# A change to a kernel

A Trainium2 kernel in Tile for eight cores. Each change is traced through the code before it is run; then its result is given, and at the end why.

## The inputs

The reference program's inputs, by name, type and shape, before any split over the cores:

~~~text
x: bfloat16 [2708, 512]
adj: bfloat16 [2708, 2708]
L1_gnn_Wks: bfloat16 [8, 512, 64]
L1_gnn_Wqs: bfloat16 [8, 512, 64]
L1_gnn_Wvs: bfloat16 [8, 512, 64]
L1_gnn_Wo: bfloat16 [8, 64, 512]
L2_gnn_W1: bfloat16 [512, 512]
L2_gnn_b1: bfloat16 [512]
L2_gnn_W3: bfloat16 [512, 512]
L2_gnn_b3: bfloat16 [512]
L2_gnn_Wf: bfloat16 [512, 512]
L2_gnn_bf: bfloat16 [512]
L3_gnn_W: bfloat16 [512, 512]
L3_gnn_b: bfloat16 [512]
~~~

## The kernel

This version passes the check below.

~~~python
from concourse import mybir
import concourse.bass as bass
from concourse.masks import make_identity
A = mybir.ActivationFunctionType
O = mybir.AluOpType
X = mybir.AxisListType
BF = mybir.dt.bfloat16
F32 = mybir.dt.float32
N = 2708
D = 512
T3 = 3
R = 339
NC = 8
P = 115
QO = (0, 112, 224)
QW = (112, 112, 115)
NB = 22
TB = ((0, 7), (7, 14), (14, 22))
CP = 352
NE = 5
W2 = NC * CP
RP = 340
GRP = [list(range(8))]
ET = mybir.EngineType
SUM_MIN, SUM_MAX = 1e-30, 1e30
SYNC = mybir.DependencyInfo(mybir.DependencyClass.Sync, mybir.DependencyReason.DATA)
def input_shard_spec():
    return {}
def kernel(tc, ins, outs):
    with tc.sbuf_pool(name="sb", bufs=1) as sb, tc.psum_pool(name="ps", bufs=2) as pp:
        with tc.manual_schedule(engines={ET.PE, ET.Activation, ET.DVE, ET.Pool}):
            good, redo = body(tc, ins, outs, sb, pp)
        with tc.If(good < 128):
            redo()
def body(tc, ins, outs, sb, pp):
    nc = tc.nc
    out = outs[0]
    x, adj = ins["x"], ins["adj"]
    pid_s = nc.sync.partition_id()
    start_s = nc.sync.snap((pid_s >> 1) * 677 + (pid_s % 2) * 338).with_bounds(min_val=0, max_val=N - R)
    pid_v = nc.vector.partition_id()
    xo = sb.tile([P, T3, D], BF, name="xo")
    adjn = sb.tile([P, T3, W2], BF, name="adjn", tag="big")
    def cols(t):
        return slice(QO[t], QO[t] + QW[t])
    def zero_pads(flat):
        v = flat.rearrange("p (k c) -> p k c", c=2 * CP)
        nc.gpsimd.memset(v[:, :, R : CP + 1], 0.0)
        nc.gpsimd.memset(v[:, :, CP + R : 2 * CP], 0.0)
    def load_adj(dst, t):
        rows = adj[bass.ds(start_s + QO[t], P), :].rearrange("p (k c) -> p k c", k=4)
        dst = dst.rearrange("p (k c) -> p k c", k=4)
        return [
            nc.sync.dma_start(out=dst[:, :, 0:R], in_=rows[:, :, 0:R]),
            nc.sync.dma_start(out=dst[:, :, CP + 1 : CP + R], in_=rows[:, :, R : 2 * R - 1]),
        ]
    for t in range(T3):
        xr = x[bass.ds(start_s + QO[t], QW[t]), :]
        nc.sync.dma_start(out=xo[: QW[t], t, :], in_=xr)
    for t in range(T3):
        zero_pads(adjn[:, t, :])
    for t in range(2):
        load_adj(adjn[:, t, :], t)
    ones = sb.tile([128, 512], BF, name="ones")
    nc.vector.memset(ones[:], 1.0)
    ident = sb.tile([128, 128], BF, name="ident")
    make_identity(nc, ident[:])
    mhalf = sb.tile([P, 8], F32, name="mhalf")
    nc.vector.memset(mhalf[:], -0.5)
    act0 = sb.tile([P, 8], F32, name="act0")
    HW = 4 * P
    emall = sb.tile([128, NE, 2 * HW + 16], BF, name="em")
    em = [emall[:, i, :] for i in range(NE)]
    vx = [sb.tile([128, 4, 132], BF, name=f"vx{q}") for q in range(T3)]
    kT = sb.tile([128, T3, 4, 128], BF, name="kT")
    rec = sb.tile([P, T3, NC], F32, name="rec")
    rdeg0 = sb.tile([P, T3], F32, name="rdeg0")
    nc.gpsimd.memset(rec[:], 1.0)
    nc.gpsimd.memset(rdeg0[:], 1.0)
    for v in vx:
        nc.gpsimd.memset(v[:], 1.0)
    nc.gpsimd.memset(kT[:, 2], 0.0)
    nc.scalar.activation(act0[:], mhalf[:], A.Exp)
    def s_tile():
        return pp.tile([128, 2, 512], F32, name="s_ps", tag="s")
    def m_tile(k, shape=None, dt=F32):
        return pp.tile(shape or [128, 512], dt, name=f"m{k}_ps", tag=f"m{k}", bufs=1)
    def c_tile(shape=None, dt=F32):
        return pp.tile(shape or [128, 512], dt, name="c_ps", tag="c")
    warm = m_tile(0)
    def keep_warm(n, first=False):
        for i in range(n):
            nc.tensor.matmul(warm[:, 8:512], ones[:, 0:128], ones[:, 0:504], start=first and i == 0, stop=True, skip_group_check=True)
    keep_warm(14, True)
    h = [sb.tile([128, D], BF, name=f"h{q}") for q in range(T3)]
    nc.gpsimd.memset(h[2][96:128, :], 0.0)
    mv = sb.tile([P, T3, 2], F32, name="mv")
    rstd = sb.tile([P, T3, 2], F32, name="rstd")
    def ln_stats(src, t, shift=True):
        w = QW[t]
        st = sb.tile([P, 6], F32, name="st", tag="st", bufs=3)
        nc.vector.bn_stats(st[:w], src[:w, t, :])
        nc.vector.bn_aggr(mv[:w, t, :], st[:w])
        nc.vector.tensor_scalar(mv[:w, t, 1:2], mv[:w, t, 1:2], 1e-5, None, O.add)
        nc.gpsimd.tensor_tensor(rstd[:w, t, 0:1], mv[:w, t, 1:2], mhalf[:w, 0:1], O.pow)
        if shift:
            nc.gpsimd.tensor_scalar(rstd[:w, t, 1:2], mv[:w, t, 0:1], rstd[:w, t, 0:1], -1.0, O.mult, O.mult)
    def ln_dve(src, t):
        w = QW[t]
        nc.vector.tensor_scalar(h[t][:w], src[:w, t, :], mv[:w, t, 0:1], rstd[:w, t, 0:1], O.subtract, O.mult)
    def ln_act(src, t):
        w = QW[t]
        return nc.scalar.activation(h[t][:w], src[:w, t, :], A.Relu, bias=rstd[:w, t, 1:2], scale=rstd[:w, t, 0:1])
    def send(cc, k, dst, src, repeat="R p f -> S p R f"):
        inc = cc.remote_dma_broadcast_einops(dst, src, remote_sem=cc.sems[k], repeat=repeat)
        cc.wait_inc(cc.sems[k], inc, acquire=[dst])
    ROWS = "R b i f -> S (R i) b f"
    def nrows(q):
        return 16 * (TB[q][1] - TB[q][0])
    def send_rows(cc, q, dst, halves=(2,)):
        b0, b1 = TB[q]
        cuts = (b0, b0 + 4, b1) if q in halves else (b0, b1)
        for i in range(len(cuts) - 1):
            rows = h[q][16 * (cuts[i] - b0) : 16 * (cuts[i + 1] - b0), :]
            send(cc, q + i, dst[:, cuts[i] : cuts[i + 1], :], rows.rearrange_multi_partition("(b i) f -> b i f", i=16), ROWS)
    g1 = sb.tile([128, NB, D], BF, name="g1")
    g2 = sb.tile([128, NC * T3 * 528], BF, name="g2")
    vall = g2[:, 0 : NB * 528].rearrange("p (b c) -> p b c", b=NB)
    g2y = vall[:, :, 0:D]
    g2o = g2[:].rearrange("p (r t f) -> p r t f", r=NC, t=T3)
    maskn = sb.tile([128, T3, W2], BF, name="maskn")
    incT = sb.tile([128, NB, RP], BF, name="incT")
    adjT = sb.tile([128, NB, RP], BF, name="adjT")
    cnt = sb.tile([P, T3], F32, name="cnt")
    sv = sb.tile([P, T3], F32, name="sv")
    dsv = sb.tile([P, T3, P], BF, name="dsv")
    def count(t):
        nc.vector.tensor_scalar(maskn[:P, t, :], adjp[:, t, :], 0.0, 0.0, O.is_gt, O.add, accum_out=cnt[:, t : t + 1])
        nc.gpsimd.tensor_scalar(sv[:, t : t + 1], cnt[:, t : t + 1], 1e-24, None, O.max)
        nc.gpsimd.tensor_tensor(sv[:, t : t + 1], sv[:, t : t + 1], mhalf[:, 0:1], O.pow)
    def diag_s(t):
        nc.vector.tensor_scalar(dsv[:, t, :], ident[:P, :P], sv[:, t : t + 1], None, O.mult)
    adjp = sb.tile([P, T3, W2], BF, name="adjp", tag="late")
    def perm(t):
        nc.vector.tensor_copy(adjp[:, t, :].rearrange("p (b r i) -> p b r i", b=NB, r=NC), adjn[:, t, :].rearrange("p (r b i) -> p b r i", b=NB, r=NC))
    def key_block(rows, b):
        return rows[:, 128 * b : 128 * b + 128]
    slots = {}
    def tr_evict(k, dstT, eng):
        q, g = k // 3, k % 3
        tl = slots[k]
        cp = nc.scalar.copy if eng == "A" else nc.vector.tensor_copy
        w = QW[q]
        if g < 2:
            d = dstT[:, 8 * g : 8 * g + 8, cols(q)].rearrange("p (a b) c -> p a b c", a=2)
            cp(d, tl[:, :, 0 : 4 * w].rearrange("p a (b c) -> p a b c", b=4))
        else:
            for a, n in ((0, 4), (1, 2)):
                b0 = 8 * g + 4 * a
                cp(dstT[:, b0 : b0 + n, cols(q)], tl[a][:, 0 : n * w].rearrange("p (b c) -> p b c", b=n))
    def tr_mm(k, with_mask):
        q, g = k // 3, k % 3
        tl = slots[k]
        w = QW[q]
        for i in range(8 if g < 2 else 6):
            bank = tl[:, i // 4, :] if g < 2 else tl[i // 4]
            o = bank[:, (i % 4) * w : (i % 4 + 1) * w]
            if with_mask:
                nc.tensor.matmul(o, key_block(maskn[:w, q, :], 8 * g + i), dsv[:w, q, :w], start=False, stop=True, skip_group_check=True)
            else:
                nc.tensor.matmul(o, key_block(adjp[:w, q, :], 8 * g + i), ident[:w, :w], start=(i % 4 == 0), stop=True, skip_group_check=True)
    def tr_adj(k, eng):
        slots[k] = s_tile() if k % 3 < 2 else [c_tile(), c_tile()]
        tr_mm(k, False)
        tr_evict(k, adjT, eng)
    def tr_inc(k, eng):
        tr_mm(k, True)
        tr_evict(k, incT, eng)
    x1 = sb.tile([P, T3, D], F32, name="x1")
    rs = sb.tile([P, T3], F32, name="rs")
    svb = sb.tile([P, T3], BF, name="svb")
    def row_sum(t):
        scratch = maskn[:P, 2, :] if t == 2 else emall[:P].rearrange("p n c -> p (n c)")[:, 0:W2]
        nc.scalar.activation(scratch, adjp[:, t, :], A.Copy, accum_out=rs[:, t : t + 1])
    def row_degree(t):
        nc.gpsimd.tensor_scalar(svb[:, t : t + 1], sv[:, t : t + 1], 1.0, None, O.mult)
        nc.gpsimd.tensor_scalar(sv[:, t : t + 1], svb[:, t : t + 1], 1.0, None, O.mult)
        nc.gpsimd.tensor_scalar(rdeg0[:, t : t + 1], cnt[:, t : t + 1], sv[:, t : t + 1], rs[:, t : t + 1], O.mult, O.add)
    lasts = []
    with tc.collective(replica_groups=GRP, shared_outs=[g1[:]], sems=3) as cc:
        for t in range(T3):
            ln_stats(xo, t)
        for t in range(T3):
            lasts.append(ln_act(xo, t))
            send_rows(cc, t, g1, ())
        perm(0)
        count(0)
        tr_adj(0, "A")
        tr_adj(1, "A")
        keep_warm(4)
        perm(1)
        diag_s(0)
        tr_inc(0, "A")
        count(1)
        nc.gpsimd.memset(emall[:, :, 6 * P - 18 :], 0.0)
        tr_adj(2, "D")
        tr_inc(1, "A")
        row_sum(0)
        row_degree(0)
        tr_inc(2, "D")
        diag_s(1)
    def wdma(out_, in_, after):
        d = nc.sync.dma_start(out=out_, in_=in_)
        tc.add_manual_dep(d.ins, after.ins.name, SYNC, reason="loads behind the gathers")
    def load_wh(name, ap):
        w = sb.tile([128, 4, NC, 64], BF, name=name)
        for c in range(4):
            wdma(w[:, c], ap.rearrange("h (p c) k -> c p h k", c=4)[c], last_h)
        return w
    last_h = lasts[-1]
    wk = load_wh("wk", ins["L1_gnn_Wks"])
    for d in load_adj(adjn[:, 2, :], 2):
        tc.add_manual_dep(d.ins, last_h.ins.name, SYNC, reason="loads behind the gathers")
    wv = sb.tile([128, NC, 4, 64], BF, name="wv")
    wdma(wv[:].rearrange("p h c k -> p h (c k)"), ins["L1_gnn_Wvs"].rearrange("h (p c) k -> p h (c k)", c=4), last_h)
    wq = load_wh("wq", ins["L1_gnn_Wqs"])
    def late_weights(after):
        bvec = sb.tile([128, 2, 4], BF, name="bvec")
        brow = sb.tile([1, 2, D], BF, name="brow")
        b13 = sb.tile([128, 2, 4], F32, name="b13")
        ws = []
        aps = (
            ("wo", ins["L1_gnn_Wo"].rearrange("h k f -> (h k) f")),
            ("w1", ins["L2_gnn_W1"]), ("w3", ins["L2_gnn_W3"]), ("wf", ins["L2_gnn_Wf"]), ("wl", ins["L3_gnn_W"]),
        )
        late = sb.tile([128, len(aps), 4, D], BF, name="late", tag="late")
        for i, (name, ap) in enumerate(aps):
            w = late[:, i]
            wdma(w, ap.rearrange("(c p) f -> p c f", p=128), after)
            ws.append(w)
            if i == 0:
                wdma(bvec[:, 0, :], ins["L2_gnn_b1"].rearrange("(c p) -> p c", p=128), after)
                wdma(bvec[:, 1, :], ins["L2_gnn_b3"].rearrange("(c p) -> p c", p=128), after)
                wdma(brow[:, 0, :], ins["L2_gnn_bf"].rearrange("(o f) -> o f", o=1), after)
                wdma(brow[:, 1, :], ins["L3_gnn_b"].rearrange("(o f) -> o f", o=1), after)
        return ws, bvec, brow, b13
    mrow = sb.tile([P, T3], F32, name="mrow")
    dm = sb.tile([P, T3, P], BF, name="dm")
    dz = sb.tile([128, RP], BF, name="dz")
    id16 = sb.tile([128, 16], BF, name="id16")
    mb = sb.tile([128, RP], BF, name="mb")
    zb = sb.tile([128, RP], BF, name="zb")
    f0 = sb.tile([P, W2 // 2], BF, name="f0", tag="e0", bufs=1)
    f1 = sb.tile([P, T3, W2 // 4], BF, name="f1", tag="th", bufs=1)
    def tie_rows(t):
        hw = W2 // 4
        v = f1[:, t, :]
        nc.vector.tensor_tensor(f0[:], adjp[:, t, 0 : W2 // 2], adjp[:, t, W2 // 2 :], O.max)
        nc.vector.tensor_tensor(v, f0[:, 0:hw], f0[:, hw:], O.max)
        nc.vector.tensor_tensor(v[:, 0:352], v[:, 0:352], v[:, 352:704], O.max)
        nc.vector.tensor_tensor(v[:, 0:176], v[:, 0:176], v[:, 176:352], O.max)
        nc.vector.tensor_reduce(mrow[:, t : t + 1], v[:, 0:176], X.X, O.max)
        nc.vector.tensor_scalar(mrow[:, t : t + 1], mrow[:, t : t + 1], 1.0, None, O.max)
        nc.vector.tensor_scalar(dm[:, t, :], ident[:P, :P], mrow[:, t : t + 1], None, O.mult)
    def tie_id():
        nc.vector.tensor_copy(id16[:], ident[:, bass.ds(nc.vector.snap(pid_v * 16), 16)])
    def tie_bcast(ts, k):
        pm = m_tile(k)
        for t in ts:
            nc.tensor.matmul(pm[:, cols(t)], ones[: QW[t], 0:128], dm[: QW[t], t, : QW[t]], start=(t == ts[0]), stop=True, skip_group_check=True)
        c = slice(QO[ts[0]], QO[ts[-1]] + QW[ts[-1]])
        nc.vector.tensor_copy(mb[:, c], pm[:, c])
        nc.vector.tensor_scalar(zb[:, c], mb[:, c], 1.0, None, O.is_equal)
        c = slice(c.start, c.stop - c.stop % 16)
        v = [z[:, c].rearrange("p (b i) -> p b i", i=16) for z in (dz, zb)]
        nc.vector.tensor_tensor(v[0], v[1], id16[:].unsqueeze(1).to_broadcast([128, (c.stop - c.start) // 16, 16]), O.mult)
        if ts[-1] == 2:
            nc.vector.tensor_tensor(dz[:, 336:R], zb[:, 336:R], id16[:, 0:3], O.mult)
    flatm = maskn[:].rearrange("p t f -> p (t f)")
    tT = [flatm[:, NB * QO[q] : NB * (QO[q] + QW[q])].rearrange("p (b c) -> p b c", b=NB) for q in range(T3)]
    def tie_mask(q, t):
        w, (b0, b1) = QW[q], TB[t]
        nc.vector.tensor_tensor(
            tT[q][:, b0:b1], adjT[:, b0:b1, cols(q)], mb[:, cols(q)].unsqueeze(1).to_broadcast([128, b1 - b0, w]), O.is_equal
        )
        if t == q:
            base = NB * QO[q] + b0 * w
            blk = flatm[:, base : base + 7 * (w + 16)].rearrange("p (b c) -> p b c", b=7)[:, :, 0:16]
            nc.vector.tensor_tensor(blk, blk, dz[:, QO[q] : QO[q] + 112].rearrange("p (b i) -> p b i", i=16), O.max)
            if q == 2:
                blk = tT[q][:, NB - 1, 112:115]
                nc.vector.tensor_tensor(blk, blk, dz[:, 336:R], O.max)
    qT = sb.tile([128, T3, 4, P], BF, name="qT")
    kall = sb.tile([128, T3, 4, NC * 128], BF, name="kall", tag="big")
    def rows_T(src, w, k, relu=False):
        pt = m_tile(k, [128, 4, 256], BF)
        hT = sb.tile([128, 4, P], BF, name="hT", tag="hT", bufs=2)
        for c in range(4):
            part = src[:, c::4] if relu else src[:, c * 128 : (c + 1) * 128]
            nc.tensor.matmul(pt[:, c, 0:w], part, ident[:w, :w], is_transpose=True, start=True, stop=True)
        if relu:
            nc.vector.tensor_scalar(hT[:, :, 0:w], pt[:, :, 0:w], 0.0, None, O.max)
        else:
            nc.vector.tensor_copy(hT[:, :, 0:w], pt[:, :, 0:w])
        return hT[:, :, 0:w]
    def l0_part(ps, q, a, b):
        for i in range(a, b):
            nc.tensor.matmul(ps[: QW[q], :], incT[:, i, cols(q)], g1[:, i, :], start=(i == 0), stop=(i == NB - 1))
    x1_keep = nc.dram_tensor("x1_keep", [P, T3, D], F32).ap()
    def l0_fin(ps, q):
        w = QW[q]
        nc.vector.reciprocal(rdeg0[:w, q : q + 1], rdeg0[:w, q : q + 1])
        nc.vector.scalar_tensor_tensor(x1[:w, q, :], ps[:w, :], rdeg0[:w, q : q + 1], xo[:w, q, :], O.mult, O.add)
        nc.sync.dma_start(out=x1_keep[:w, q, :], in_=x1[:w, q, :])
        ln_stats(x1, q, False)
    def proj_T(w, hT, k, done, cuts=(1,)):
        pk = m_tile(k)
        n = hT.shape[2]
        for j in range(4):
            for c in range(4):
                nc.tensor.matmul(
                    pk[:, j * n : (j + 1) * n], w[:, c, 2 * j : 2 * j + 2, :].rearrange("p h k -> p (h k)"), hT[:, c, :],
                    start=(c == 0 and j == 0), stop=(c == 3), skip_group_check=True,
                )
            if j in cuts:
                yield
        done(pk[:, 0 : 4 * n].rearrange("p (j q) -> p j q", j=4))
        yield
    def project(cc, q, ks, with_z=True):
        w = QW[q]
        hT = rows_T(h[q][:w], w, ks[0], True)
        yield
        def k_done(pk):
            n = nrows(q)
            kv = kT[:, q, :, 0:n].rearrange("p j (i b) -> p j b i", i=16)
            nc.vector.tensor_copy(kv[:, :, 0:7], pk[:, :, 0:112].rearrange("p j (b i) -> p j b i", b=7))
            if w > 112:
                nc.vector.tensor_copy(kv[:, :, 7, 0 : w - 112], pk[:, :, 112:w])
            send(cc, 2 * q, kall[:, q, :, 0 : NC * n].rearrange("p j (r c) -> p j r c", r=NC), kT[:, q, :, 0:n], "R p j f -> S p j R f")
        yield from proj_T(wk, hT, ks[1], k_done)
        pv = m_tile(ks[2])
        for c in range(4):
            nc.tensor.matmul(pv[:w, :], hT[:, c, :], wv[:, :, c, :], start=(c == 0), stop=(c == 3))
            if c == 1:
                yield
        (nc.vector.tensor_copy if q else nc.scalar.copy)(
            vx[q][:w, :, 0:130].rearrange("p j (h k) -> p j h k", h=2)[:, :, :, 0:64],
            pv[:w, :].rearrange("p (j h k) -> p j h k", j=4, h=2),
        )
        send(cc, 2 * q + 1, vall[:, TB[q][0] : TB[q][1], :], vx[q][: nrows(q)].rearrange("p j c -> p (j c)").rearrange_multi_partition("(b i) f -> b i f", i=16), ROWS)
        yield
        def q_done(pq):
            if not with_z:
                nc.vector.tensor_copy(qT[:, q, :, 0:w], pq)
                return
            nc.vector.tensor_tensor(qT[:, q, :, 0:w], pq, zb[:, cols(q)].unsqueeze(1).to_broadcast([128, 4, w]), O.mult)
        yield from proj_T(wq, hT, ks[3], q_done, (0, 1, 2) if q else (1,))
    def run(g, n):
        for _ in range(n):
            next(g)
    SEGS = ((0, (0, 1)), (1, (0, 1, 2)), (0, (2,)), (2, (0, 1, 2)))
    units = [(q, t, j, hf, g) for g, (q, ts) in enumerate(SEGS) for t in ts for j in range(4) for hf in range(2)]
    sps, accs = {}, {}
    def unit(u):
        q, t, j, hf, _ = units[u]
        b0, b1 = TB[t]
        return q, t, j, range(b0 + 4 * hf, min(b0 + 4 * hf + 4, b1)), QW[q]
    def qk(u):
        if u >= len(units):
            return
        q, t, j, blocks, w = unit(u)
        sp = sps[u] = s_tile()
        for i, b in enumerate(blocks):
            b0, b1 = TB[t]
            nb = b1 - b0
            for hh in range(2):
                nc.tensor.matmul(
                    sp[:, hh, i * w : (i + 1) * w],
                    kall[hh * 64 : hh * 64 + 64, t, j, b - b0 : b - b0 + 127 * nb + 1 : nb], qT[hh * 64 : hh * 64 + 64, q, j, 0:w],
                    start=(i == 0), stop=True, skip_group_check=True,
                )
    def soft(u):
        q, t, j, blocks, w = unit(u)
        n = len(blocks) * w
        e = sb.tile([128, 2 * HW], BF, name="e", tag="e", bufs=3)
        ev = e[:, 0 : 2 * n].rearrange("p (a b) -> p a b", a=2)
        m = em[u % NE]
        a = nc.scalar.activation(ev, sps.pop(u)[:, :, 0:n], A.Exp, scale=0.125)
        mask = tT[q][:, blocks[0] : blocks[-1] + 1, :].rearrange("p r c -> p (r c)").unsqueeze(1).to_broadcast([128, 2, n])
        nc.vector.tensor_tensor(m[:, 0 : 2 * n].rearrange("p (a b) -> p a b", a=2), ev, mask, O.mult)
        return a
    def av(u):
        q, t, j, blocks, w = unit(u)
        g = units[u][4]
        if g not in accs:
            accs[g] = [c_tile(), c_tile()]
        first, last = TB[SEGS[g][1][0]][0], TB[SEGS[g][1][-1]][1] - 1
        for hh in range(2):
            a = accs[g][(2 * j + hh) // 4]
            col = ((2 * j + hh) % 4) * 65
            for i, b in enumerate(blocks):
                c0 = (hh * len(blocks) + i) * w
                nc.tensor.matmul(
                    a[:, col : col + 65], em[u % NE][:, c0 : c0 + 128], vall[:, b, j * 132 + hh * 65 : j * 132 + hh * 65 + 65],
                    start=(col == 0 and b == first), stop=(b == last), skip_group_check=True,
                )
    spill = sb.tile([P, NC, 65], F32, name="spill", tag="e0", bufs=1)
    def put_aside(g):
        w = QW[SEGS[g][0]]
        for i in range(2):
            nc.vector.tensor_copy(spill[:w, 4 * i : 4 * i + 4].rearrange("p h k -> p (h k)"), accs[g][i][:w, 0:260])
    def attn_out(cc, q, acc, on_act, aside=False):
        w = QW[q]
        oq = sb.tile([P, NC, 64], BF, name="oq", tag="oq", bufs=1)
        for i in range(2):
            v = acc[i][:w, 0:260].rearrange("p (h k) -> p h k", h=4)
            if aside:
                sp = spill[:w, 4 * i : 4 * i + 4]
                nc.vector.tensor_tensor(sp, sp, v, O.add)
                v = sp
            r = rec[:w, q, 4 * i : 4 * i + 4]
            nc.vector.reciprocal(r, v[:, :, 64])
            nc.vector.tensor_tensor(oq[:w, 4 * i : 4 * i + 4], v[:, :, 0:64], r.unsqueeze(2).to_broadcast([w, 4, 64]), O.mult)
            if not on_act:
                yield
        spread = 0 if on_act else 1
        yield
        for _ in range(spread):
            yield
        oT = rows_T(oq[:w].rearrange("p h k -> p (h k)"), w, 0)
        yield
        for _ in range(spread):
            yield
        po = m_tile(1)
        for j in range(4):
            nc.tensor.matmul(po[:w, :], oT[:, j, :], wo[:, j, :], start=(j == 0), stop=(j == 3))
            if j == 1 and spread:
                yield
        for _ in range(spread):
            yield
        nc.vector.tensor_tensor(x1[:w, q, :], po[:w, :], x1[:w, q, :], O.add)
        for _ in range(2 * spread):
            yield
        ln_stats(x1, q)
        for _ in range(2 * spread):
            yield
        if on_act:
            ln_act(x1, q)
        else:
            hp = sb.tile([P, D], BF, name="hp", tag="hp", bufs=1)
            nc.vector.tensor_scalar(hp[:w], x1[:w, q, :], rstd[:w, q, 0:1], rstd[:w, q, 1:2], O.mult, O.add)
            yield
            nc.vector.tensor_scalar(h[q][:w], hp[:w], 0.0, None, O.max)
        if cc is not None:
            send_rows(cc, q, g1)
    def step(u):
        a = soft(u)
        qk(u + 2)
        if u > 1:
            av(u - 2)
        return a
    ORDER = [(0, 0), (1, 0), (2, 0), (0, 1), (0, 2), (1, 1), (1, 2), (2, 1), (2, 2)]
    HEAD = 4
    class Agg:
        def __init__(self, gsrc, aT, live, order=ORDER, head=HEAD):
            self.gsrc, self.aT, self.live = gsrc, aT, live
            two, one = s_tile(), s_tile()
            self.acc = [b[:, 0 : 4 * w].rearrange("p (f c) -> p f c", f=4) for b, w in zip((two[:, 0, :], one[:, 0, :], two[:, 1, :]), QW)]
            self.tail = order[head:]
            self.blocks(order[:head], None)
        def rest(self, chain, pre=()):
            self.live = list(pre)
            self.blocks(self.tail, chain)
            return self.live
        def blocks(self, order, chain):
            for q, t in order:
                for half in range(2):
                    b0, b1 = TB[t]
                    for b in range(b0, b0 + 4) if half == 0 else range(b0 + 4, b1):
                        for f in range(4):
                            nc.tensor.matmul(
                                self.acc[q][:, f, :], self.gsrc[:, b, f * 128 : (f + 1) * 128], self.aT[:, b, cols(q)],
                                start=(f == 0 and b == 0), stop=(b == NB - 1), skip_group_check=True,
                            )
                    for g in self.live:
                        next(g, None)
                if t == 2:
                    self.live.append(chain(q, self.acc[q]))
                    next(self.live[-1])
            if chain is None:
                drain(self.live)
    def drain(live):
        for _ in range(12):
            for g in live:
                next(g, None)
    acc0 = m_tile(1)
    l0_part(acc0, 0, 0, 7)
    tr_adj(3, "A")
    tr_adj(4, "A")
    tr_adj(5, "D")
    tie_rows(0)
    tie_id()
    l0_part(acc0, 0, 7, 14)
    tr_inc(3, "A")
    tr_inc(4, "A")
    tr_inc(5, "D")
    l0_part(acc0, 0, 14, 22)
    row_sum(1)
    row_degree(1)
    l0_fin(acc0, 0)
    acc1 = c_tile()
    l0_part(acc1, 1, 0, 11)
    ln_dve(x1, 0)
    with tc.collective(replica_groups=GRP, shared_outs=[kall[:], g2[:]], sems=6) as cc:
        pr0 = project(cc, 0, (0, 0, 0, 0))
        run(pr0, 1)
        perm(2)
        l0_part(acc1, 1, 11, 12)
        run(pr0, 2)
        tr_adj(6, "A")
        tr_adj(7, "A")
        tie_bcast((0,), 1)
        count(2)
        l0_part(acc1, 1, 12, 16)
        run(pr0, 2)
        diag_s(2)
        tr_inc(6, "A")
        tr_inc(7, "A")
        run(pr0, 2)
        tie_mask(0, 0)
        l0_part(acc1, 1, 16, 22)
        qk(0)
        qk(1)
        l0_fin(acc1, 1)
        tr_adj(8, "D")
        acc2 = m_tile(1)
        pr1 = project(cc, 1, (0, 0, 0, 0))
        pr2 = project(cc, 2, (0, 1, 0, 1))
        done = 0
        for u in range(18):
            step(u)
            if u == 0:
                ln_dve(x1, 1)
            if u == 1:
                tr_inc(8, "D")
            n = {1: 2, 2: 3, 3: 3, 4: 2, 5: 4}.get(u, 0)
            if u == 4:
                run(pr1, 1)
                tie_mask(0, 1)
            if u == 5:
                run(pr1, 2)
            l0_part(acc2, 2, done, done + n)
            done += n
            if u == 5:
                run(pr1, 2)
                l0_part(acc2, 2, done, NB)
            if u == 6:
                tie_rows(1)
            if u == 7:
                row_sum(2)
                row_degree(2)
                tie_bcast((1,), 0)
                l0_fin(acc2, 2)
            if u in (8, 9, 10, 11):
                run(pr1, 1)
            if u == 9:
                ln_dve(x1, 2)
            if u == 11:
                tie_mask(1, 0)
            if u == 12:
                tie_rows(2)
            if 13 <= u < 18:
                run(pr2, 1)
            if u == 17:
                put_aside(0)
    with tc.collective(replica_groups=GRP, shared_outs=[g1[:]], sems=4) as cc:
        hooks = []
        for u in range(18, len(units)):
            a = step(u)
            if u == 18:
                tie_bcast((2,), 0)
            if u == 22:
                (wo, w1, w3, wf, wl), bvec, brow, b13 = late_weights(a)
            if u == 41:
                hooks.append(attn_out(cc, 1, accs[1], False))
            if u == 49:
                hooks.append(attn_out(cc, 0, accs[2], False, True))
            for g in hooks:
                next(g, None)
            if u in (35, 36, 37, 38):
                run(pr2, 1)
            if u in (19, 22, 25, 28, 31, 34):
                tie_mask(*{19: (1, 1), 22: (1, 2), 25: (0, 2), 28: (2, 0), 31: (2, 1), 34: (2, 2)}[u])
            if u == 36:
                nc.vector.tensor_copy(b13[:], bvec[:])
        av(len(units) - 2)
        av(len(units) - 1)
        last = attn_out(cc, 2, accs[3], True)
        next(last)
        ag = Agg(g1, adjT, [last])
    def ev4(tgt, bias=None):
        g = sb.tile([128, 4, P], BF, name="gT", tag="gT", bufs=2)
        g = g[:, :, 0 : tgt.shape[2]]
        if bias is None:
            nc.vector.tensor_copy(g[:, 0:2, :], tgt[:, 0:2, :])
            nc.scalar.copy(g[:, 2:4, :], tgt[:, 2:4, :])
            return g
        for f in range(4):
            if f % 2:
                nc.scalar.activation(g[:, f, :], tgt[:, f, :], A.Relu, bias=b13[:, bias, f : f + 1])
            else:
                nc.vector.tensor_scalar(g[:, f, :], tgt[:, f, :], b13[:, bias, f : f + 1], 0.0, O.add, O.max)
        return g
    def rows_mm(g, w, k, extra=()):
        py = m_tile(k)
        n, m = w.shape[2], g.shape[2]
        for c in range(4):
            nc.tensor.matmul(py[:m, 0:n], g[:, c, :], w[:, c, :], start=(c == 0), stop=(c == 3 and not extra))
        for i, (l, r) in enumerate(extra):
            nc.tensor.matmul(py[:m, 0:n], l[:, :m], r, start=False, stop=(i == len(extra) - 1))
        return py[:m, 0:n]
    ccol = sb.tile([128, NB + 1], F32, name="ccol")
    call = sb.tile([128, NC, NB + 1], F32, name="call")
    safe = sb.tile([P, 2, T3 * NC], F32, name="safe")
    safeb = sb.tile([128, 1], BF, name="safeb")
    nsafe = sb.tile([1, 1], mybir.dt.int32, name="nsafe")
    csum = sb.tile([128, NB], F32, name="csum")
    sel = sb.tile([128, 8, 16], F32, name="sel")
    blk8 = sb.tile([128, 8], F32, name="blk8")
    cown = sb.tile([P, NB], F32, name="cown")
    rdeg = sb.tile([P, T3], F32, name="rdeg")
    flg = sb.tile([128, 2], F32, name="flg")
    dup = sb.tile([128, 1], F32, name="dup")
    bb = sb.tile([P, D], BF, name="bb")
    cdr = sb.tile([P, T3], F32, name="cdr")
    nc.gpsimd.memset(flg[:, 0:1], 0.0)
    nc.gpsimd.memset(flg[:, 1:2], -1.0)
    nc.gpsimd.memset(rdeg[:], 1.0)
    nc.gpsimd.memset(ccol[:, NB : NB + 1], 1.0)
    def mask_step(i):
        for m in range(3 * i, min(3 * i + 3, NB)):
            nc.vector.tensor_scalar(incT[:, m, 0:R], adjT[:, m, 0:R], 0.0, 0.0, O.not_equal, O.add, accum_out=ccol[:, m : m + 1])
    rsum = flatm[:, 0 : 11 * R]
    def degrees():
        for i in range(8):
            mask_step(i)
            yield
        nc.vector.tensor_copy(dup[:], flg[:, bass.ds(nc.vector.snap(pid_v % 2), 1)])
        nc.vector.scalar_tensor_tensor(ccol[:, 0:NB], incT[:, :, 0], dup[:], ccol[:, 0:NB], O.mult, O.add)
        flat = rec[:].rearrange("p q h -> p (q h)")
        nc.vector.tensor_scalar(safe[:, 0, :], flat, SUM_MIN, None, O.is_ge)
        nc.vector.tensor_scalar(safe[:, 1, :], flat, SUM_MAX, None, O.is_le)
        nc.vector.tensor_reduce(ccol[:P, NB : NB + 1], safe[:].rearrange("p a b -> p (a b)"), X.X, O.min)
        t1 = rsum[:].rearrange("p (m c) -> p m c", m=11)
        for i, (a, b) in enumerate(((0, 3), (3, 6), (6, 9), (9, 11))):
            nc.vector.tensor_tensor(t1[:, a:b], incT[:, a:b, 0:R], incT[:, 11 + a : 11 + b, 0:R], O.add)
            if i % 2:
                yield
        nc.vector.tensor_tensor(t1[:, 0:5], t1[:, 0:5], t1[:, 5:10], O.add)
        nc.vector.tensor_tensor(t1[:, 0], t1[:, 0], t1[:, 10], O.add)
        yield
        nc.vector.tensor_tensor(t1[:, 0:2], t1[:, 0:2], t1[:, 2:4], O.add)
        nc.vector.tensor_tensor(t1[:, 0], t1[:, 0], t1[:, 1], O.add)
        nc.vector.tensor_tensor(t1[:, 0], t1[:, 0], t1[:, 4], O.add)
        yield
        nc.vector.tensor_copy(sel[:], id16[:].unsqueeze(1).to_broadcast([128, 8, 16]))
        nc.vector.tensor_reduce(blk8[:], ident[:].rearrange("p (b i) -> p b i", i=16), X.X, O.add)
        yield
    def phase1(ag, pre=()):
        with tc.collective(replica_groups=GRP, shared_outs=[g2[:]], sems=4) as cc:
            def conv1(q, tgt):
                g = ev4(tgt)
                w = QW[q]
                yield
                ph = c_tile()
                for f in range(4):
                    for c in range(4):
                        nc.tensor.matmul(ph[:, f * w : (f + 1) * w], w1[:, c, f * 128 : (f + 1) * 128], g[:, c, :], start=(c == 0 and f == 0), stop=(c == 3), skip_group_check=True)
                hr = ev4(ph[:, 0 : 4 * w].rearrange("p (f c) -> p f c", f=4), 0)
                yield
                py = rows_mm(hr, w3, q % 2)
                nc.scalar.copy(h[q][:w], py)
                send_rows(cc, q, g2y)
            return Agg(g2y, adjT, ag.rest(conv1, pre))
    def scales():
        own = sb.tile([P, 1], F32, name="own")
        pr = c_tile()
        nc.tensor.matmul(pr[:P, :], ones[0:1, :P], brow[:, 1, :], start=True, stop=True)
        nc.vector.tensor_copy(bb[:], pr[:P, :])
        yield
        pr = c_tile()
        for q in range(T3):
            nc.tensor.matmul(pr[:P, q : q + 1], rsum[:, QO[q] : QO[q] + P], ones[:, 0:1], start=(q == 0), stop=True, skip_group_check=True)
        yield
        nc.vector.tensor_reduce(csum[:], call[:, :, 0:NB].rearrange("p r m -> p m r"), X.X, O.add)
        nc.vector.tensor_reduce(safeb[:], call[:, :, NB], X.X, O.min)
        yield
        pc = m_tile(0)
        nc.tensor.matmul(pc[:P, 0:NB], sel[:].rearrange("p b i -> p (b i)")[:, :P], csum[:], start=True, stop=True)
        yield
        nc.vector.memset(own[:], 0.0)
        nc.vector.tensor_scalar(own[0:1, :], dup[0:1, :], -1.0, None, O.mult)
        for q in range(T3):
            b0, b1 = TB[q]
            nc.vector.tensor_tensor(cown[:, b0:b1], pc[:P, b0:b1], blk8[:P, 0 : b1 - b0], O.mult)
        for q in range(T3):
            w = QW[q]
            nc.vector.tensor_reduce(rdeg[:w, q : q + 1], cown[:w, TB[q][0] : TB[q][1]], X.X, O.add)
        yield
        nc.vector.tensor_tensor(rdeg[:, 0:1], rdeg[:, 0:1], own[:], O.add)
        nc.vector.reciprocal(rdeg[:], rdeg[:])
        nc.vector.tensor_tensor(cdr[:], pr[:P, 0:T3], rdeg[:], O.mult)
        yield
        pn = m_tile(0)
        nc.tensor.matmul(pn[0:1, 0:1], safeb[:], ones[:, 0:1], start=True, stop=True)
        yield
        nc.vector.tensor_copy(nsafe[:], pn[0:1, 0:1])
    ag = phase1(ag, [degrees()])
    def phase2(ag, first):
        outs_ = [g1[:], call[:]] if first else [g1[:]]
        with tc.collective(replica_groups=GRP, shared_outs=outs_, sems=5 if first else 4) as cc:
            def conv2(q, tgt):
                g = ev4(tgt, 1)
                yield
                py = rows_mm(g, wf, q % 2, [(ones[0:1, :], brow[:, 0, :])])
                w = QW[q]
                th = sb.tile([P, D], F32, name="th", tag="th", bufs=1)
                nc.scalar.activation(th[:w], py, A.Tanh)
                nc.vector.tensor_tensor(x1[:w, q, :], x1[:w, q, :], th[:w], O.add)
                ln_stats(x1, q)
                yield
                yield
                yield
                yield
                ln_act(x1, q)
                send_rows(cc, q, g1)
            if first:
                send(cc, 4, call[:], ccol[:])
            return Agg(g1, incT, ag.rest(conv2) + ([scales()] if first else []), ORDER, 4)
    ag = phase2(ag, True)
    ov = out[:, :].rearrange("(k c) f -> c k f", k=4)
    def add_bias():
        for q in range(T3):
            w = QW[q]
            nc.vector.scalar_tensor_tensor(x1[:w, q, :], bb[:w], cdr[:w, q : q + 1], x1[:w, q, :], O.mult, O.add)
            yield
    def phase3(ag, pre):
        with tc.collective(replica_groups=GRP, shared_outs=[g2[:]], sems=6) as cc:
            def final(q, tgt):
                g = ev4(tgt)
                yield
                w = QW[q]
                for hf in range(2):
                    c = slice(hf * 256, hf * 256 + 256)
                    k = 2 * q + hf
                    py = rows_mm(g, wl[:, :, c], k % 2)
                    nc.vector.scalar_tensor_tensor(h[q][:w, c], py, rdeg[:w, q : q + 1], x1[:w, q, c], O.mult, O.add)
                    send(cc, k, g2o[:w, :, q, c], h[q][:w, c])
                    r0 = QO[q]
                    nc.sync.dma_start(out=ov[r0 : r0 + w, :, c], in_=g2o[:w, 0:8:2, q, c])
                    lo = 1 if q == 0 else 0
                    (nc.scalar if q == 2 else nc.sync).dma_start(out=ov[338 + r0 + lo : 338 + r0 + w, :, c], in_=g2o[lo:w, 1:8:2, q, c])
            drain(ag.rest(final, [pre]))
    phase3(ag, add_bias())
    good = nc.values_load(nsafe[0:1, 0:1], min_val=0, max_val=128)
    def redo():
        for q in range(T3):
            nc.sync.dma_start(out=x1[: QW[q], q, :], in_=x1_keep[: QW[q], q, :])
        with tc.collective(replica_groups=GRP, shared_outs=[kall[:], g2[:]], sems=6) as cc:
            for q in range(T3):
                ln_stats(x1, q)
                ln_act(x1, q)
                for _ in project(cc, q, (0, 1, 0, 1), with_z=False):
                    pass
        adq, ex = maskn[:P, 0, :], maskn[:P, 1, :]
        scr = g1[:P].rearrange("p b f -> p (b f)").bitcast(F32)
        bias, sc = scr[:, 0:W2], scr[:, W2 : 2 * W2]
        mx = sb.tile([P, 2], F32, name="mx")
        for q in range(T3):
            w = QW[q]
            exT = maskn[:, 2, 0 : NB * w].rearrange("p (b c) -> p b c", b=NB)
            zero_pads(adq)
            load_adj(adq, q)
            blk = adq[:w, bass.ds(nc.vector.snap(pid_v * CP + QO[q]), w)]
            nc.vector.tensor_tensor(blk, blk, ident[:w, :w], O.max)
            nc.vector.tensor_scalar(bias, adq, -1.0, 1e16, O.add, O.mult)
            accs[q] = [c_tile(), c_tile()]
            for hd in range(NC):
                j, hh = hd // 2, hd % 2
                for t in range(T3):
                    sp = s_tile()
                    n = nrows(t)
                    for a in range(2):
                        nc.tensor.matmul(
                            sp[:w, a, 0 : 4 * n], qT[hh * 64 : hh * 64 + 64, q, j, 0:w],
                            kall[hh * 64 : hh * 64 + 64, t, j, 4 * a * n : 4 * (a + 1) * n], start=True, stop=True,
                        )
                    for a in range(2):
                        for r in range(4):
                            c0 = (4 * a + r) * CP + QO[t]
                            v = [z[:w, c0 : c0 + n].rearrange("p (b i) -> p b i", i=16) for z in (sc, bias)]
                            s = sp[:w, a, r * n : (r + 1) * n].rearrange("p (i b) -> p b i", i=16)
                            nc.vector.scalar_tensor_tensor(v[0], s, 0.125, v[1], O.mult, O.add)
                nc.vector.tensor_reduce(mx[:w, 0:1], sc[:w], X.X, O.max)
                nc.vector.tensor_scalar(mx[:w, 1:2], mx[:w, 0:1], -1.0, None, O.mult)
                nc.scalar.activation(
                    ex[:w].rearrange("p (b r i) -> p r b i", b=NB, r=NC), sc[:w].rearrange("p (r b i) -> p r b i", b=NB, r=NC), A.Exp, bias=mx[:w, 1:2]
                )
                for g in range(3):
                    pt = m_tile(g % 2, [128, 8, 128], BF)
                    nb = min(8, NB - 8 * g)
                    for i in range(nb):
                        nc.tensor.matmul(pt[:, i, 0:w], key_block(ex[:w], 8 * g + i), ident[:w, :w], is_transpose=True, start=True, stop=True)
                    nc.vector.tensor_copy(exT[:, 8 * g : 8 * g + nb, :], pt[:, 0:nb, 0:w])
                col = (hd % 4) * 65
                for b in range(NB):
                    nc.tensor.matmul(
                        accs[q][hd // 4][:w, col : col + 65], exT[:, b, :], vall[:, b, j * 132 + hh * 65 : j * 132 + hh * 65 + 65],
                        start=(hd % 4 == 0 and b == 0), stop=(b == NB - 1), skip_group_check=True,
                    )
            for _ in attn_out(None, q, accs[q], True):
                pass
        with tc.collective(replica_groups=GRP, shared_outs=[g1[:]], sems=3) as cc:
            for q in range(T3):
                send_rows(cc, q, g1, ())
        ag = phase1(Agg(g1, adjT, []))
        ag = phase2(ag, False)
        phase3(ag, add_bias())
    return good, redo
~~~

## The check

Each version is built for the chip and then run in the instruction-level simulator with its race detector on. The run must end, and the outputs must be finite and agree with the reference within bounds. A version can fail by a data race, a semaphore race, a deadlock, NaN or inf, wrong values, a read of memory that it has not written, or a refusal by the build. The simulator fills memory that was never written with NaN and refuses most reads of bytes that still belong to an earlier tile. Tile gives a tile its slot at its first write; tiles of one tag take their slots in the order in which the code first writes them, while other ready work may be reordered; a deadlock over slots is found when the kernel is built.

## Change 1, to the kernel above

~~~diff
--- before.py
+++ after.py
@@ -151,11 +151,11 @@
         tl = slots[k]
         cp = nc.scalar.copy if eng == "A" else nc.vector.tensor_copy
         w = QW[q]
-        if g < 2:
+        if g < 2 and q < 2:
             d = dstT[:, 8 * g : 8 * g + 8, cols(q)].rearrange("p (a b) c -> p a b c", a=2)
             cp(d, tl[:, :, 0 : 4 * w].rearrange("p a (b c) -> p a b c", b=4))
         else:
-            for a, n in ((0, 4), (1, 2)):
+            for a, n in ((0, 4), (1, 4 if g < 2 else 2)):
                 b0 = 8 * g + 4 * a
                 cp(dstT[:, b0 : b0 + n, cols(q)], tl[a][:, 0 : n * w].rearrange("p (b c) -> p b c", b=n))
     def tr_mm(k, with_mask):
@@ -163,14 +163,17 @@
         tl = slots[k]
         w = QW[q]
         for i in range(8 if g < 2 else 6):
-            bank = tl[:, i // 4, :] if g < 2 else tl[i // 4]
+            bank = tl[:, i // 4, :] if g < 2 and q < 2 else tl[i // 4]
             o = bank[:, (i % 4) * w : (i % 4 + 1) * w]
             if with_mask:
                 nc.tensor.matmul(o, key_block(maskn[:w, q, :], 8 * g + i), dsv[:w, q, :w], start=False, stop=True, skip_group_check=True)
             else:
                 nc.tensor.matmul(o, key_block(adjp[:w, q, :], 8 * g + i), ident[:w, :w], start=(i % 4 == 0), stop=True, skip_group_check=True)
     def tr_adj(k, eng):
-        slots[k] = s_tile() if k % 3 < 2 else [c_tile(), c_tile()]
+        if k >= 6:
+            slots[k] = [m_tile(0), m_tile(1)]
+        else:
+            slots[k] = s_tile() if k % 3 < 2 else [c_tile(), c_tile()]
         tr_mm(k, False)
         tr_evict(k, adjT, eng)
     def tr_inc(k, eng):
@@ -180,7 +183,7 @@
     rs = sb.tile([P, T3], F32, name="rs")
     svb = sb.tile([P, T3], BF, name="svb")
     def row_sum(t):
-        scratch = maskn[:P, 2, :] if t == 2 else emall[:P].rearrange("p n c -> p (n c)")[:, 0:W2]
+        scratch = emall[:P].rearrange("p n c -> p (n c)")[:, 0:W2]
         nc.scalar.activation(scratch, adjp[:, t, :], A.Copy, accum_out=rs[:, t : t + 1])
     def row_degree(t):
         nc.gpsimd.tensor_scalar(svb[:, t : t + 1], sv[:, t : t + 1], 1.0, None, O.mult)
@@ -207,6 +210,7 @@
         tr_inc(1, "A")
         row_sum(0)
         row_degree(0)
+        tr_adj(3, "A")
         tr_inc(2, "D")
         diag_s(1)
     def wdma(out_, in_, after):
@@ -219,10 +223,10 @@
         return w
     last_h = lasts[-1]
     wk = load_wh("wk", ins["L1_gnn_Wks"])
+    wv = sb.tile([128, NC, 4, 64], BF, name="wv")
+    wdma(wv[:].rearrange("p h c k -> p h (c k)"), ins["L1_gnn_Wvs"].rearrange("h (p c) k -> p h (c k)", c=4), last_h)
     for d in load_adj(adjn[:, 2, :], 2):
         tc.add_manual_dep(d.ins, last_h.ins.name, SYNC, reason="loads behind the gathers")
-    wv = sb.tile([128, NC, 4, 64], BF, name="wv")
-    wdma(wv[:].rearrange("p h c k -> p h (c k)"), ins["L1_gnn_Wvs"].rearrange("h (p c) k -> p h (c k)", c=4), last_h)
     wq = load_wh("wq", ins["L1_gnn_Wqs"])
     def late_weights(after):
         bvec = sb.tile([128, 2, 4], BF, name="bvec")
@@ -256,9 +260,12 @@
         hw = W2 // 4
         v = f1[:, t, :]
         nc.vector.tensor_tensor(f0[:], adjp[:, t, 0 : W2 // 2], adjp[:, t, W2 // 2 :], O.max)
+        yield
         nc.vector.tensor_tensor(v, f0[:, 0:hw], f0[:, hw:], O.max)
+        yield
         nc.vector.tensor_tensor(v[:, 0:352], v[:, 0:352], v[:, 352:704], O.max)
         nc.vector.tensor_tensor(v[:, 0:176], v[:, 0:176], v[:, 176:352], O.max)
+        yield
         nc.vector.tensor_reduce(mrow[:, t : t + 1], v[:, 0:176], X.X, O.max)
         nc.vector.tensor_scalar(mrow[:, t : t + 1], mrow[:, t : t + 1], 1.0, None, O.max)
         nc.vector.tensor_scalar(dm[:, t, :], ident[:P, :P], mrow[:, t : t + 1], None, O.mult)
@@ -494,92 +501,90 @@
             for g in live:
                 next(g, None)
     acc0 = m_tile(1)
+    tr_adj(4, "A")
     l0_part(acc0, 0, 0, 7)
-    tr_adj(3, "A")
-    tr_adj(4, "A")
+    drain([tie_rows(0)])
+    tie_id()
     tr_adj(5, "D")
-    tie_rows(0)
-    tie_id()
     l0_part(acc0, 0, 7, 14)
+    drain([tie_rows(1)])
+    l0_part(acc0, 0, 14, 22)
     tr_inc(3, "A")
     tr_inc(4, "A")
-    tr_inc(5, "D")
-    l0_part(acc0, 0, 14, 22)
+    tr_inc(5, "A")
     row_sum(1)
     row_degree(1)
     l0_fin(acc0, 0)
     acc1 = c_tile()
-    l0_part(acc1, 1, 0, 11)
+    l0_part(acc1, 1, 0, 8)
     ln_dve(x1, 0)
+    masks = {4: (0, 1), 13: (1, 0), 20: (1, 1), 27: (1, 2), 30: (0, 2), 33: (2, 0), 36: (2, 1), 39: (2, 2)}
     with tc.collective(replica_groups=GRP, shared_outs=[kall[:], g2[:]], sems=6) as cc:
         pr0 = project(cc, 0, (0, 0, 0, 0))
         run(pr0, 1)
         perm(2)
-        l0_part(acc1, 1, 11, 12)
-        run(pr0, 2)
-        tr_adj(6, "A")
-        tr_adj(7, "A")
-        tie_bcast((0,), 1)
+        l0_part(acc1, 1, 8, 10)
+        run(pr0, 4)
+        tie_bcast((0, 1), 1)
+        row_sum(2)
         count(2)
-        l0_part(acc1, 1, 12, 16)
+        row_degree(2)
+        l0_part(acc1, 1, 10, 16)
         run(pr0, 2)
         diag_s(2)
-        tr_inc(6, "A")
-        tr_inc(7, "A")
-        run(pr0, 2)
         tie_mask(0, 0)
-        l0_part(acc1, 1, 16, 22)
+        l0_part(acc1, 1, 16, 19)
         qk(0)
         qk(1)
+        l0_part(acc1, 1, 19, 22)
         l0_fin(acc1, 1)
-        tr_adj(8, "D")
-        acc2 = m_tile(1)
+        acc2 = None
         pr1 = project(cc, 1, (0, 0, 0, 0))
         pr2 = project(cc, 2, (0, 1, 0, 1))
+        ties = tie_rows(2)
         done = 0
-        for u in range(18):
+        for u in range(26):
             step(u)
             if u == 0:
+                tr_adj(6, "D")
+            if u == 2:
+                tr_inc(6, "D")
+            if u == 3:
                 ln_dve(x1, 1)
-            if u == 1:
-                tr_inc(8, "D")
-            n = {1: 2, 2: 3, 3: 3, 4: 2, 5: 4}.get(u, 0)
+            if u in masks:
+                tie_mask(*masks[u])
             if u == 4:
                 run(pr1, 1)
-                tie_mask(0, 1)
             if u == 5:
                 run(pr1, 2)
+                tr_adj(7, "A")
+                tr_inc(7, "A")
+                run(pr1, 2)
+                tr_adj(8, "A")
+                tr_inc(8, "D")
+                acc2 = m_tile(1)
+            n = {5: 4}.get(u, 2 if 7 <= u < 16 else 0)
             l0_part(acc2, 2, done, done + n)
             done += n
-            if u == 5:
-                run(pr1, 2)
-                l0_part(acc2, 2, done, NB)
-            if u == 6:
-                tie_rows(1)
-            if u == 7:
-                row_sum(2)
-                row_degree(2)
-                tie_bcast((1,), 0)
+            if u == 15:
                 l0_fin(acc2, 2)
-            if u in (8, 9, 10, 11):
+            if u in (9, 10, 11, 12):
                 run(pr1, 1)
-            if u == 9:
-                ln_dve(x1, 2)
-            if u == 11:
-                tie_mask(1, 0)
-            if u == 12:
-                tie_rows(2)
-            if 13 <= u < 18:
-                run(pr2, 1)
+            if u in (8, 10, 12, 14):
+                next(ties, None)
             if u == 17:
                 put_aside(0)
+            if u == 19:
+                ln_dve(x1, 2)
+            if 20 <= u < 25:
+                run(pr2, 1)
+            if u == 25:
+                tie_bcast((2,), 0)
     with tc.collective(replica_groups=GRP, shared_outs=[g1[:]], sems=4) as cc:
         hooks = []
-        for u in range(18, len(units)):
+        for u in range(26, len(units)):
             a = step(u)
-            if u == 18:
-                tie_bcast((2,), 0)
-            if u == 22:
+            if u == 26:
                 (wo, w1, w3, wf, wl), bvec, brow, b13 = late_weights(a)
             if u == 41:
                 hooks.append(attn_out(cc, 1, accs[1], False))
@@ -589,9 +594,9 @@
                 next(g, None)
             if u in (35, 36, 37, 38):
                 run(pr2, 1)
-            if u in (19, 22, 25, 28, 31, 34):
-                tie_mask(*{19: (1, 1), 22: (1, 2), 25: (0, 2), 28: (2, 0), 31: (2, 1), 34: (2, 2)}[u])
-            if u == 36:
+            if u in masks:
+                tie_mask(*masks[u])
+            if u == 40:
                 nc.vector.tensor_copy(b13[:], bvec[:])
         av(len(units) - 2)
         av(len(units) - 1)
~~~

### Trace

**Step 1. The hunks, in order.**
- `tr_evict`, `tr_mm`: for q = 2 the target is now always a list of banks, never a two-bank tile.
- `tr_adj`: k ≥ 6 takes `[m_tile(0), m_tile(1)]` (tags m0 and m1, one buffer each) in place of tags s and c.
- `row_sum(2)`: scratch moves from `maskn[:P, 2, :]` to `emall`, elements 0:2816.
- `tr_adj(3, "A")` moves into the first collective, before `tr_inc(2, "D")`.
- The `wv` load goes ahead of the third `adjn` load.
- `tie_rows` becomes a generator with three yields.
- Main schedule: `tie_rows(1)` early, `tie_bcast((0, 1), 1)` merged, row sum and degree of t = 2 early, `tr_adj(6..8)` inside the unit loop, `acc2` late, second collective's loop to u = 25, masks from a table.
- Third collective: starts at u = 26, weights at 26, `b13` at 40.

**Step 2. Shapes in the list form.** For k = 6, w = 115, `i` runs 0..7, and `tl[i // 4]` gives m0 for 0..3 and m1 for 4..7. Columns end at 4·115 = 460 of 512 fp32, so each output stays in one bank. `start=(i % 4 == 0)` opens each bank once. Eviction uses `(1, 4 if g < 2 else 2)`: eight blocks for g = 0, 1 and six for g = 2, matching the matmul count. For q < 2, g < 2 the two-bank tile from `s_tile()` is still indexed `tl[:, i // 4, :]`; for q < 2, g = 2 the list of c tiles remains. The forms agree for all nine k.

**Step 3. Does anything else write banks m0 or m1 between `tr_adj(k)` and `tr_inc(k)`?** `tr_inc` adds with `start=False`. The Trainium skill, on PSUM, says a first matmul clears the bits of the whole bank, so none may write there in between; with one buffer, another m0 or m1 tile taken there would be a slot cycle.
- k = 6: `tr_adj` at u = 0, `tr_inc` at u = 2. `step` takes only s and c tiles; `pr1` starts at u = 4; `acc2` is None and `l0_part` gets an empty range (n = 0). No m tile is taken.
- k = 7, 8: `tr_adj` and `tr_inc` are adjacent at u = 5.

No tile comes between in any of the three cases.

**Step 4. Are m0 and m1 free at those points?** Count `project` yields for `pr1`: rows_T 1; wk, cut at j = 1, 2; V 2; wq with cuts (0, 1, 2), 4; total 9. Runs: 1 at u = 4, 2 at u = 5 (K evicted and sent), then k = 7, then 2 (V evicted), then k = 8, then 4 at u = 9..12. Every pause around `tr_adj` falls after an eviction, so m0 is not held. m1: `acc0` ends in `l0_fin(acc0, 0)`, `tie_bcast((0, 1), 1)` reads its tile out at once, then k = 6, 7, 8, then `acc2`. `acc2` lives u = 5..15, and `pr1` has ks all 0. `pr2`, which uses m1, starts at u = 20. At u = 25 `pr2` has had five runs (1 + 2 + 2), so `tie_bcast((2,), 0)` finds m0 evicted. No cycle here.

**Step 5. Tags s and c.** `tr_adj(3)` takes an s slot after `tr_inc(0)` and `tr_inc(1)` have freed both; `slots[2]` holds the c pair, a different tag. `tr_adj(4)` takes the second s slot. `tr_adj(5)` needs both c slots, freed by `tr_inc(2)`. `acc1` comes after `tr_inc(5)`; `accs[0]` is taken in `av(0)` at u = 2, after `l0_fin(acc1, 1)`. `qk(0)` and `qk(1)` need s, freed by `tr_inc(3)` and `tr_inc(4)`. In code order every slot request follows the last access that frees it.

**Step 6. Is `acc2` summed completely?** n is 4 at u = 5 and 2 for u = 7..15, nine trips: 4 + 18 = 22 = NB. The first call has i = 0 (start), the last i = 21 (stop), and `l0_fin(acc2, 2)` stands at u = 15 after `l0_part`. `incT` columns of q = 2 are all written by `tr_inc(8)` earlier in u = 5. `acc1`: 8 + 2 + 6 + 3 + 3 = 22.

**Step 7. The `emall` scratch.** 2816 elements cover em 0..2 (936 each) and 8 elements of em 3. Could this destroy a live probability? `row_sum(2)` stands before `qk(0)` and every `soft`, so no unit has written em. It does overwrite the zeroed tails of em 0..2 with `adjp` values. Tails are read through `em[...][:, c0 : c0 + 128]` as surplus stationary columns, which land in output rows past w; `put_aside` and `attn_out` read `[:w]` only. The values are finite copies of `adj` and zero pads, and `row_sum(0)` leaves the same kind there. Harmless.

**Step 8. `maskn` against `tT`.** Flat ranges: tT[0] 0:2464, tT[1] 2464:4928, tT[2] 4928:7458; maskn rows start at 0, 2816, 5632. maskn[2] is live from `count(2)` to `tr_inc(8)` at u = 5. Up to then only tie_mask(0,0) and (0,1) write, below 1568. The (1,0) mask at u = 13 ends at 3248, after `tr_inc(3..5)` have read maskn[1]. (2,0) comes at u = 33. No overlap with live data.

**Step 9. Masks, keys and queries in time?** Units: q0 t0 0–7, t1 8–15; q1 16–39; q0 t2 40–47; q2 48–71. Mask calls at 4, 13, 20, 27, 30, 33, 36, 39 precede first uses 8, 16, 24, 32, 40, 48, 56, 64. K of t = 1 is sent at u = 5, first `qk(8)` in step 6. V of t = 1 is first read by `av(8)` in step 10. qT of q = 1 is done at u = 12, `qk(16)` in step 14. K and V of t = 2 are done at u = 24, still inside the second collective; `qk(32)` is in step 30. qT of q = 2 is done at 38, `qk(48)` in step 46, with `zb` columns from u = 25.

**Step 10. Tie rows.** Three yields make four parts: u = 8, 10, 12, 14. `f0` is last read at u = 10; `spill`, same tag e0, is first written at u = 17. `adjp` is last read at u = 8; `late` is written from u = 26. `drain([tie_rows(0)])` gives 12 nexts, enough for four. `tie_bcast((0, 1), 1)` has dm for both; c = 0:224 is a multiple of 16, `id16` exists, and `zb` is written before `pr0`'s last runs (1 + 4 + 2 = 7) reach `q_done`.

**Step 11. Degree order.** `row_degree(2)` now rounds sv to bf16 before `diag_s(2)`; dsv is bf16, so its values do not change. cnt and rs are both written first.

**Step 12. Collectives and loads.** `perm(2)`, the last reader of `adjn`, still precedes `pr0`'s send into `kall`, tag "big". g1 is last read in the layer at u = 15, before the third collective shares it. How the collective signals readiness is not printed; the order of calls it depends on is kept. `bvec` is loaded at 26, copied at 40, and `wo` is first needed after 41.

**Step 13. Weighing.** No fault was found. The riskiest new access is the accumulation of `tr_inc(6, "D")` into m0 and m1 two units after `tr_adj(6, "D")`; it is closed by `if u == 4: run(pr1, 1)`, the first later taker of m0, and by `acc2 = m_tile(1)` after `tr_inc(8, "D")`. The forecast is a pass.

Verdict before the run: it passes the check (chance of passing: 86 in 100).

### Result

The version passed the check.

## Why change 1 passed

A near version deadlocked:

~~~text
concourse.bass_interp.DeadlockException: Deadlock detected!
Tile c_ps_1010 (needed by I-1012, InstMatmult from kernel.py::410) is waiting for a slot of tag 'c' of pool 'ps' (bufs=2); all of that tag's slots are held by c_ps_580, c_ps_581.
Tile spill_317 (needed by I-996, InstTensorCopy from kernel.py::418) is waiting for a slot of tag 'e0' of pool 'sb' (bufs=1); all of that tag's slots are held by f0_313.
If the tiles on a line above must be live at the same time, raise bufs= for their tag or give some of them another tag.
Core 0, ins I-997, InstTensorCopy from kernel.py::418 deadlocked waiting for instruction I-996, InstTensorCopy from kernel.py::418 to start in instruction I-997
[cut]
~~~

From that version to this one:

~~~diff
--- before.py
+++ after.py
@@ -571,5 +571,5 @@
             if u in (9, 10, 11, 12):
                 run(pr1, 1)
-            if u in (16, 18, 20, 22):
+            if u in (8, 10, 12, 14):
                 next(ties, None)
             if u == 17:
~~~

The easiest place to break is tag "e0". `f0` and `spill` share it with `bufs=1`, so `spill` gets the slot only after the last access to `f0`. `put_aside(0)` first writes `spill` at u = 17, on DVE, an engine listed in `tc.manual_schedule`, whose order is the written one.

Here `if u in (8, 10, 12, 14):` drives `ties`. Part one writes `f0` at u = 8, part two reads it for the last time at u = 10, and the slot is free seven units before `put_aside`. In the passing kernel `tie_rows(2)` ran whole at u = 12, which protected it likewise.

The near version used `(16, 18, 20, 22)`: `f0` is written at 16 and read at 18, with `put_aside` at 17 between them. The message says so: `spill_317`, needed by I-996, waits for 'e0', held by `f0_313`. The read that would free `f0` stands behind I-996 on DVE. The 'c' line follows: `c_ps_1010` waits for `c_ps_580` and `c_ps_581`, likely `accs[0]`, which the copies in `put_aside` must read first.

The slot rule comes from the check's text and the message; the order comes from the code. The simulator pass settles nothing about a chip.

The trace in hindsight. Step 10 decided it: "`f0` is last read at u = 10; `spill`, same tag e0, is first written at u = 17". Recounted, four parts run at 8, 10, 12 and 14, and the second holds the last read of `f0`. Step 13 ranks the m0/m1 accumulation as riskiest; the near run shows e0 was the tighter spot, though step 10 had closed it.

The recounts hold: 9 yields of `pr1`, 4 + 18 = 22 blocks for `acc2`, 2816 = 3·936 + 8, the `tT` bounds, the mask units. 

Step 12 leaves the collective's readiness signal as not printed; the pass settles that doubt for the simulator only.

To carry over. When a helper that shares a one-buffer tag with a later tile is split into parts spread over a loop, check that the part with the last access runs before the other tile's first write on the same in-order engine.
